# A change to a kernel

A Trainium2 kernel in raw Bass. Each change is traced through the code before it is run; then its result is given, and at the end why.

## The inputs

From the reference program:

~~~python
kernel_name = 'mk_flamingo_gated_d4_seqx_r8_c29ca9'
~~~

The reference program's inputs, by name, type and shape:

~~~text
x: float32 [16, 56, 256]
ctx_512: float32 [16, 1500, 64]
g_xattn: float32 [4]
g_ffn: float32 [4]
L0_xattn_Wq: float32 [256, 256]
L0_xattn_Wkv_expand: float32 [512, 64]
L0_xattn_Wout: float32 [256, 256]
L0_ffn_Wg: float32 [16, 256]
L0_ffn_W1: float32 [16, 176, 256]
L0_ffn_W2: float32 [16, 256, 176]
L0_ffn_W3: float32 [16, 176, 256]
L0_ffn_W1s: float32 [352, 256]
L0_ffn_W2s: float32 [256, 352]
L0_ffn_W3s: float32 [352, 256]
L1_xattn_Wq: float32 [2048, 256]
L1_xattn_w_kc_q: float32 [16, 128, 192]
L1_xattn_w_kc_kv: float32 [16, 128, 64]
L1_xattn_W_qr: float32 [16, 192, 64]
L1_xattn_W_kr: float32 [16, 64, 64]
L1_xattn_Wo: float32 [256, 2048]
L1_ffn_weight: float8_e4m3fn [256, 256]
L1_ffn_weight_scale: float32 []
L1_ffn_input_scale: bfloat16 []
L2_xattn_Wq: float32 [2048, 256]
L2_xattn_w_kc_q: float32 [16, 128, 192]
L2_xattn_w_kc_kv: float32 [16, 128, 64]
L2_xattn_W_qr: float32 [16, 192, 64]
L2_xattn_W_kr: float32 [16, 64, 64]
L2_xattn_Wo: float32 [256, 2048]
L2_ffn_router_w: float32 [256, 8]
L2_ffn_gate_w: float32 [8, 256, 512]
L2_ffn_up_w: float32 [8, 256, 512]
L2_ffn_down_w: float32 [8, 512, 256]
L3_xattn_Wq: float32 [2048, 256]
L3_xattn_w_kc_q: float32 [16, 128, 192]
L3_xattn_w_kc_kv: float32 [16, 128, 64]
L3_xattn_W_qr: float32 [16, 192, 64]
L3_xattn_W_kr: float32 [16, 64, 64]
L3_xattn_Wo: float32 [256, 2048]
L3_ffn_router_w: float32 [16, 256]
L3_ffn_expert_bias: float32 [16]
L3_ffn_gate_proj: float32 [16, 256, 224]
L3_ffn_up_proj: float32 [16, 256, 224]
L3_ffn_down_proj: float32 [16, 224, 256]
~~~

## The kernel

This version passes the check below. Parts that the changes do not touch are left out, as marked.

~~~python
from contextlib import ExitStack
import numpy as np
import concourse.bass as bass
from concourse import mybir
FP32 = mybir.dt.float32
F32R = mybir.dt.float32r
BF16 = mybir.dt.bfloat16
U8 = mybir.dt.uint8
I32 = mybir.dt.int32
ALU = mybir.AluOpType
ACT = mybir.ActivationFunctionType
AX = mybir.AxisListType
B, S, H, L, D = 16, 56, 256, 1500, 64
NH, K, CQ = 16, 128, 192
T = B * S
NT = T // 128
# ... lines 17 to 21 left out
SB = 500
NS = L // SB
CG = NC // NS
# ... lines 25 to 31 left out
PIECES = NS * NT
PARTS = ((0, 0), (0, 1), (1, 0))
E1, I1 = 8, 512
TILES = (T + E1 * 127) // 128
IC = I1 // 128
GATE, UP, DOWN = 0, KC * I1, 2 * KC * I1
EXPERT = DOWN + IC * H
class Count:
    def __init__(self, eng, sem):
        self.eng, self.sem, self.n = eng, sem, 0
    def mark(self, ins):
        self.n += 1
        ins.then_inc(self.sem, 1)
    def link(self, ins):
        self.mark(ins)
        self.eng.wait_ge(self.sem, self.n)
class Semaphores:
    EACH = 40
    def __init__(self, nc, stack):
        self.sets = [[stack.enter_context(nc.semaphore(f"set{i}_{n}")) for n in range(self.EACH)] for i in range(2)]
        self.used, self.turn = [0, 0], 0
    def start(self):
        self.turn = 1 - self.turn
        self.used[self.turn] = 0
    def take(self):
        n = self.used[self.turn]
        self.used[self.turn] = n + 1
        return self.sets[self.turn][n]
    def clear_earlier(self, sp):
        for sem in self.sets[1 - self.turn][:self.used[1 - self.turn]]:
            sp.sem_clear(sem)
class Stage:
    semaphores = None
    def __init__(self, nc, name):
        self.nc, self.name, self.stack, self.started = nc, name, ExitStack(), False
    def __enter__(self):
        self.stack.__enter__()
        return self
    def __exit__(self, *a):
        return self.stack.__exit__(*a)
    def sb(self, name, shape, dt=FP32, side=None):
        return self.stack.enter_context(self.nc.sbuf_tensor(f"{self.name}_{name}", shape, dt, side=side))
    def sem(self, name):
        if not self.started:
            self.started = True
            self.semaphores.start()
        return self.semaphores.take()
def from_first(eng, steps, step):
# ... lines 80 to 85 stand in the diff
        k0, v0 = G["k0"], G["v0"]
        with nc.Block() as block:
            @block.sync
            def _(sp):
                Stage.semaphores.clear_earlier(sp)
                for dst, src in ((G["x"][:, :, :], G["x_in"]), (G["ident"][:, :], G["ident_in"]),
                                 (G["gate"][:, 0:4], G["g_xattn"].broadcast_to([128, 4])),
                                 (G["gate"][:, 4:8], G["g_ffn"].broadcast_to([128, 4]))):
                    sp.dma_start(dst, src).then_inc(loaded, 16)
                sp.wait_ge(zeroed, 2)
                for u in range(2):
                    sp.dma_start(k0[64 * u:64 * u + 64, :, S * u:S * u + S],
                                 G["ctx0T"][:, HALF * u:HALF * u + HALF].rearrange("d (m s) -> d m s", s=S)
                                 ).then_inc(loaded, 16)
                    sp.dma_start(v0[64 * u:64 * u + S, :, D * u:D * u + D],
                                 G["ctx0N"][:, B // 2 * u:B // 2 * u + B // 2, :]).then_inc(loaded, 16)
            @block.gpsimd
            def _(pool):
                pool.memset(k0[:, :, :], 0.0).then_inc(zeroed, 1)
                pool.memset(v0[:, :, :], 0.0).then_inc(zeroed, 1)
            @block.scalar
            def _(act):
                act.wait_ge(loaded, 128)
                act.activation(G["tanh"][:, :], G["gate"][:, :], ACT.Tanh).then_inc(tanh_done, 1)
class Rotation:
    BANKS = (6, 7)
    ROWS = ((0, 120), (120, KP))
    def __init__(self, G, keep):
        self.G = G
        self.cosN, self.sinN = keep.sb("cosN", [KP, NC * D]), keep.sb("sinN", [KP, NC * D])
        self.cn = keep.sb("cn", [KP, 2, 2, NC * D])
        self.cm = G["xn"][0:KP].rearrange("p t h -> p (t h)")[:, 0:2 * NC * D].rearrange("p (b n) -> p b n", b=2)
        self.out_n, self.out_t = G["kvn_out"], G["kvt_out"]
    def start(self, st):
        self.cr = st.sb("cr", [KP, NC, 2, D])
        self.hi, self.lo = st.sb("hi", [128, 2, L], F32R), st.sb("lo", [128, 2, L], F32R)
        self.in_n = [st.sem(f"in_n{u}") for u in range(2)]
        self.sin_n, self.cos_n, self.sum_n, self.turned, self.hi_t, self.lo_t = (
            st.sem(n) for n in ("sin_n", "cos_n", "sum_n", "turned", "hi_t", "lo_t"))
    def ahead(self):
        for dst, src in ((self.cosN, "cosN"), (self.sinN, "sinN")):
            for a, z in self.ROWS:
                yield dst[a:z, :], self.G[src][a:z, :]
        for m in range(2):
            for a, z in self.ROWS:
                yield self.cn[a:z, m], self.pair(m, a, z)
    def pair(self, m, a, z):
        return self.G["ctxN"][2 * m:2 * m + 2, a:z].rearrange("b p n -> p b n")
# ... lines 134 to 166 left out
    def bank(self, m, g):
        return self.G["PS"][self.BANKS[(3 * m + g) % 2]]
    def turn(self, pe, m, g):
        pe.wait_ge(self.sum_n, 2 * m + 2)
        if 3 * m + g >= 2:
            pe.wait_ge(self.lo_t, 3 * m + g - 1)
        for c in range(CG):
            last = pe.transpose(self.bank(m, g)[:, KP * c:KP * c + KP],
                                self.cr[:, CG * g + c].rearrange("p b d -> p (b d)"), self.G["ident"][0:KP, 0:KP])
        last.then_inc(self.turned, 1)
    def turned_highs(self, act, m, g):
        if g == 0 and m >= 2:
            act.wait_ge(self.out_t[m % 2], m // 2 * 32)
        act.wait_ge(self.turned, 3 * m + g + 1)
        act.activation(self.hi[:, m % 2, SB * g:SB * g + SB], self.bank(m, g)[:, 0:SB],
                       ACT.Copy).then_inc(self.hi_t, 1)
    def turned_lows(self, dve, m, g):
        dve.wait_ge(self.hi_t, 3 * m + g + 1)
        o = slice(SB * g, SB * g + SB)
        dve.tensor_tensor(self.lo[:, m % 2, o], self.bank(m, g)[:, 0:SB], self.hi[:, m % 2, o].bitcast(FP32),
                          ALU.subtract).then_inc(self.lo_t, 1)
class FoldWeights:
    def __init__(self, G, st, l, side=None):
        HD = H // NH
        if l == 0:
            shapes = {"wq": [HD, NH, H], "wk": [HD, NH, D], "wv": [HD, NH, D], "wo": [HD, NH, H]}
        else:
            shapes = {"wqr": [D, NH, CQ], "wkr": [D, NH, D], "wc": [K, NH, CQ] if l == 2 else [CQH, 2, NH, K],
                      "wq": [K, NH, H], "wv": [K, NH, D], "wo": [K, NH, H]}
        self.tiles = {n: st.sb(n, shape, side=side) for n, shape in shapes.items()}
        self.sources = {n: G[f"L{l}_{n}"] for n in shapes}
        self.arrived = {n: G["weights_in"][n] for n in shapes}
        cut = ("wc", "wq", "wo") if l else ()
        self.pieces = [(n, a, z) for n, shape in shapes.items() for a, z in (
            ((0, shape[1] // 2), (shape[1] // 2, shape[1])) if n in cut else ((0, shape[1]),))]
        for n, _, _ in self.pieces:
            G["weights_expected"][n] += 16
        self.expected = dict(G["weights_expected"])
    def __getitem__(self, n):
        return self.tiles[n]
    def load_piece(self, sp, i):
        n, a, z = self.pieces[i]
        sp.dma_start(self.tiles[n][:, a:z, :], self.sources[n][:, a:z, :]).then_inc(self.arrived[n], 16)
    def load_one(self, sp, name):
        for i, piece in enumerate(self.pieces):
            if piece[0] == name:
                self.load_piece(sp, i)
    def load(self, sp):
        for i in range(len(self.pieces)):
            self.load_piece(sp, i)
# ... lines 217 to 223 stand in the diff
        ve, sd, r, t = (st.sb(n, [128, NT]) for n in ("ve", "sd", "r", "t"))
        xn = G["xn"]
        chain, var_ready, sqrt_done, xn_ready, tr_done, copied = (
            st.sem(n) for n in ("chain", "var_ready", "sqrt_done", "xn_ready", "tr_done", "copied"))
        with nc.Block() as block:
            @block.sync
            def _(sp):
                Stage.semaphores.clear_earlier(sp)
                if W:
                    W.load(sp)
                    for dst, src in G["ahead"]:
                        sp.dma_start(dst, src).then_inc(G["ahead_in"], 16)
                    for dst, src in G["tables"]:
                        sp.dma_start(dst, src).then_inc(G["tables_in"], 16)
            @block.vector
            def _(dve):
                c = Count(dve, chain)
                for i in range(NT):
                    c.mark(dve.bn_stats(stats[:, i, :], x[:, i, :]))
                for i in range(NT):
                    dve.wait_ge(chain, i + 1)
                    c.mark(dve.bn_aggr(mv[:, i, :], stats[:, i, :]))
                dve.wait_ge(chain, c.n)
                dve.tensor_scalar(ve[:, :], mv[:, :, 1], EPS, None, ALU.add).then_inc(var_ready, 1)
                dve.wait_ge(sqrt_done, 1)
                c.link(dve.reciprocal(r[:, :], sd[:, :]))
                c.link(dve.tensor_tensor(t[:, :], r[:, :], r[:, :], ALU.mult))
                c.link(dve.tensor_tensor(t[:, :], t[:, :], ve[:, :], ALU.mult))
                c.link(dve.tensor_scalar(t[:, :], t[:, :], -0.5, 1.5, ALU.mult, ALU.add))
                c.link(dve.tensor_tensor(r[:, :], r[:, :], t[:, :], ALU.mult))
                for i in range(NT):
                    dve.tensor_scalar(xn[:, i, :], x[:, i, :], mv[:, i, 0:1], r[:, i:i + 1],
                                      ALU.subtract, ALU.mult).then_inc(xn_ready, 1)
            @block.scalar
            def _(act):
                act.wait_ge(var_ready, 1)
                act.activation(sd[:, :], ve[:, :], ACT.Sqrt).then_inc(sqrt_done, 1)
                for i in range(NT):
                    act.wait_ge(tr_done, i + 1)
                    act.activation(xT[:, :, 128 * i:128 * i + 128],
# ... lines 264 to 269 stand in the diff
                        last = pe.transpose(PS[i][:, 128 * k:128 * k + 128], xn[:, i, 128 * k:128 * k + 128],
                                            ident[:, :])
                    last.then_inc(tr_done, 1)
def fold_small(nc, G, W, A, Bm):
    PS = G["PS"]
    wq, wk, wv, wo = (W[n] for n in ("wq", "wk", "wv", "wo"))
    with Stage(nc, "fold0") as st:
        a_ready, b_ready, a_done, b_done = (st.sem(n) for n in ("a_ready", "b_ready", "a_done", "b_done"))
        with nc.Block() as block:
            @block.sync
            def _(sp):
                Stage.semaphores.clear_earlier(sp)
            @block.tensor
            def _(pe):
                W.wait(pe)
                for g in range(4):
                    for h in range(4 * g, 4 * g + 4):
                        for k in range(KC):
                            o = (k * 4 + h % 4) * D
                            last = pe.matmul(PS[g][:, o:o + D], wq[:, h, 128 * k:128 * k + 128], wk[:, h, :],
                                             start=True, stop=True)
                    last.then_inc(a_ready, 1)
                for g in range(4):
                    for h in range(4 * g, 4 * g + 4):
                        o = h % 4 // 2 * H
                        last = pe.matmul(PS[4 + g][h % 2 * 64:h % 2 * 64 + 64, o:o + H], wv[:, h, :], wo[:, h, :],
                                         start=True, stop=True)
                    last.then_inc(b_ready, 1)
            @block.scalar
            def _(act):
                for g in range(4):
                    act.wait_ge(a_ready, g + 1)
                    act.activation(A[:, :, 4 * g:4 * g + 4, :],
                                   PS[g][:, :].rearrange("p (k h d) -> p k h d", k=KC, h=4),
                                   ACT.Copy).then_inc(a_done, 1)
            @block.vector
            def _(dve):
                for g in range(4):
                    dve.wait_ge(b_ready, g + 1)
                    dve.tensor_copy(Bm[:, 2 * g:2 * g + 2, :],
                                    PS[4 + g][:, :].rearrange("p (h n) -> p h n", h=2)).then_inc(b_done, 1)
def fold_latent(nc, G, l, W, A, Bm):
    PS = G["PS"]
    wq, wqr, wkr, wv, wo, wc = (W[n] for n in ("wq", "wqr", "wkr", "wv", "wo", "wc"))
    with Stage(nc, f"fold{l}") as st:
        M, Nn = st.sb("M", [K, NH, D]), st.sb("N", [CQH, 2, NH, D])
        n_ready, b_ready, m_ready, a_ready = (st.sem(n) for n in ("n_ready", "b_ready", "m_ready", "a_ready"))
        n_done, b_done, m_done, a_done = (st.sem(n) for n in ("n_done", "b_done", "m_done", "a_done"))
# ... lines 318 to 377 left out
        self.PS, self.W, self.A, self.Bm, self.four, self.two = G["PS"], W, A, Bm, four, two
# ... lines 379 to 404 left out
    def copy_keys(self, act, g):
        act.wait_ge(self.m_ready, g + 1)
        act.activation(self.M[:, 8 * g:8 * g + 8, :], self.PS[self.four[g]][:, :].rearrange("p (h d) -> p h d", h=8),
                       ACT.Copy).then_inc(self.m_done, 1)
    def values(self, pe, g):
        if g == 0:
            self.W.wait(pe, "wv", "wo")
        if g >= 2:
            pe.wait_ge(self.b_done, g - 1)
        for h in (2 * g, 2 * g + HH, 2 * g + 1, 2 * g + 1 + HH):
            o, r = h % 2 * H, h // HH * 64
            last = pe.matmul(self.PS[self.two[g % 2]][r:r + 64, o:o + H], self.W["wv"][:, h, :], self.W["wo"][:, h, :],
                             start=True, stop=True)
        last.then_inc(self.b_ready, 1)
    def copy_values(self, act, g):
        act.wait_ge(self.b_ready, g + 1)
        act.activation(self.Bm[:, 2 * g:2 * g + 2, :],
                       self.PS[self.two[g % 2]][:, :].rearrange("p (h n) -> p h n", h=2), ACT.Copy).then_inc(self.b_done, 1)
    def queries(self, pe, g):
        if g == 0:
            self.W.wait(pe, "wq")
            pe.wait_ge(self.m_done, 2)
        for h in range(4 * g, 4 * g + 4):
            for k in range(KC):
                o = (k * 4 + h % 4) * D
                last = pe.matmul(self.PS[self.four[g]][:, o:o + D], self.W["wq"][:, h, 128 * k:128 * k + 128],
                                 self.M[:, h, :], start=True, stop=True)
        last.then_inc(self.a_ready, 1)
    def copy_queries(self, act, g):
        act.wait_ge(self.a_ready, g + 1)
        act.activation(self.A[:, :, 4 * g:4 * g + 4, :],
                       self.PS[self.four[g]][:, :].rearrange("p (k h d) -> p k h d", k=KC, h=4),
                       ACT.Copy).then_inc(self.a_done, 1)
QUERY_GROUPS = [(2 * m + o, e) for e in range(2) for m in range(NP // 2) for o in range(2)]
HALF_STORES = NP // 2 * 16
def queries(nc, G, l, A, q_all):
    PS, xT = G["PS"], G["xT"]
    with Stage(nc, f"q{l}") as st:
        q_ready, hi_done, lo_done = (st.sem(n) for n in ("q_ready", "hi_done", "lo_done"))
        groups = QUERY_GROUPS
        with nc.Block() as block:
            @block.tensor
            def _(pe):
                for n, (p, e) in enumerate(groups):
                    if n >= 4:
                        pe.wait_ge(lo_done, 2 * (n - 3))
                    for k in range(KC):
                        last = pe.matmul(PS[n % 4][:, 0:HALF],
# ... lines 453 to 458 stand in the diff
    @block.sync
    def _(sp):
        Stage.semaphores.clear_earlier(sp)
        store_groups(sp, G, l, q_all, groups, lo_done)
def load_keys(sp, G, b):
    for half in range(2):
        sp.dma_start(G["kh"][64 * half:64 * half + 64, b % 4, :].bitcast(FP32),
                     G["kvt_hi"][b * D:b * D + D, :]).then_inc(G["qk_in"][b % 4], 16)
def load_queries(sp, G, b):
    for half in range(2):
        sp.dma_start(G["qt"][64 * half:64 * half + 64, b % 4, :].bitcast(FP32), G["q"][b][0:D, :]
                     ).then_inc(G["qk_in"][b % 4], 16)
def store_groups(sp, G, l, q_all, groups, lo_done):
    for b in range(2):
        load_keys(sp, G, b)
    for n in range(1, len(groups), 2):
        p, e = groups[n]
        sp.wait_ge(lo_done, 2 * n + 2)
        b0, c0 = B // 2 * e, 2 * (p - 1) * S
        sp.dma_start(G["q"][b0:b0 + B // 2, :, c0:c0 + 4 * S].rearrange("b p n -> p b n"),
                     q_all[:, b0:b0 + B // 2, 2 * (p - 1):2 * (p + 1), :].rearrange("p b h s -> p b (h s)").bitcast(FP32)
                     ).then_inc(G["q_out"][e], 16)
        if n == NP - 1:
            sp.wait_ge(G["q_out"][0], HALF_STORES * l)
            for b in range(2):
                load_queries(sp, G, b)
def split_queries(block, PS, q_all, groups, q_ready, hi_done, lo_done):
    def places(n, p, e, odd):
        src = PS[n % 4][64 * odd:64 * odd + 64, 0:HALF].rearrange("p (b s) -> p b s", s=S)
        b0 = B // 2 * e
        return src, q_all[0:64, b0:b0 + B // 2, 2 * p + odd, :], q_all[64:128, b0:b0 + B // 2, 2 * p + odd, :]
    @block.scalar
    def _(act):
        for n, (p, e) in enumerate(groups):
            act.wait_ge(q_ready, n + 1)
            for odd in range(2):
                src, hi, _ = places(n, p, e, odd)
                act.activation(hi, src, ACT.Copy).then_inc(hi_done, 1)
    @block.vector
    def _(dve):
        for n, (p, e) in enumerate(groups):
            dve.wait_ge(hi_done, 2 * n + 2)
            for odd in range(2):
                src, hi, lo = places(n, p, e, odd)
                dve.tensor_tensor(lo, src, hi.bitcast(FP32), ALU.subtract).then_inc(lo_done, 1)
def rotated_queries(nc, G, Q, N, q_all):
    PS, xT = G["PS"], G["xT"]
    with Stage(nc, "q2") as st:
        cos, sin = st.sb("cos", [CQH, 2, S]), st.sb("sin", [CQH, 2, S])
        tc, ts = st.sb("tc", [CQH, 4, 2, HALF]), st.sb("ts", [CQH, 2, 2, HALF])
        xh, xl = G["kh"][:, 2:2 + KC, 0:T], G["qt"]
        x_high, x_split = st.sem("x_high"), st.sem("x_split")
        tables, big_ready, mul_done, rot_done, q_ready, hi_done, lo_done = (
            st.sem(n) for n in ("tables", "big_ready", "mul_done", "rot_done", "q_ready", "hi_done", "lo_done"))
        units = [(p, e, odd) for p, e in QUERY_GROUPS for odd in range(2)]
        with nc.Block() as block:
            @block.sync
            def _(sp):
                Stage.semaphores.clear_earlier(sp)
                sp.dma_start(cos[:, :, :], G["cosQ"]).then_inc(tables, 16)
                sp.dma_start(sin[:, :, :], G["sinQ"]).then_inc(tables, 16)
                store_groups(sp, G, 2, q_all, [(p, e) for p, e, odd in units if not odd], lo_done)
            @block.tensor
            def _(pe):
                def big(u):
                    p, e, odd = units[u]
                    if u >= 2:
                        pe.wait_ge(mul_done, 4 * (u - 1))
                    for c in range(2):
                        for n in range(3 * KC):
                            k, (pq, px) = n // 3, PARTS[n % 3]
                            last = pe.matmul(PS[4 + u % 2 * 2 + c][0:CQH, 0:HALF],
                                             Q[:, pq, 2 * p + odd, k, CQH * c:CQH * c + CQH],
                                             xl[:, 2 + e, HALF * k:HALF * k + HALF] if px else xh[:, k, HALF * e:HALF * e + HALF],
                                             start=n == 0, stop=n == 3 * KC - 1)
                    last.then_inc(big_ready, 1)
                def small(g):
                    p, e, _ = units[2 * g]
                    if g >= 4:
                        pe.wait_ge(lo_done, 2 * (g - 3))
                    pe.wait_ge(rot_done, 2 * g + 2)
                    for c in range(2):
                        for odd in range(2):
                            last = pe.matmul(PS[g % 4][64 * odd:64 * odd + 64, 0:HALF], N[:, c, 2 * p + odd, :],
                                             tc[:, (2 * g + odd) % 4, c, :], start=c == 0, stop=c == 1)
                    last.then_inc(q_ready, 2)
                for g in range(len(units) // 2 + 1):
                    if g == 0 or g == NP:
                        pe.wait_ge(x_split, 1 + g // NP)
# ... lines 548 to 555 stand in the diff
                b0 = B // 2 * e
                return src, q_all[0:64, b0:b0 + B // 2, 2 * p + odd, :], q_all[64:128, b0:b0 + B // 2, 2 * p + odd, :]
            @block.scalar
            def _(act):
                act.activation(xh[:, :, :], xT[:, :, :], ACT.Copy).then_inc(x_high, 1)
                for g in range(len(units) // 2):
                    act.wait_ge(q_ready, 2 * g + 2)
                    for odd in range(2):
                        src, hi, _ = places(g, odd)
                        act.activation(hi, src, ACT.Copy).then_inc(hi_done, 1)
            @block.vector
            def _(dve):
                def lows(g):
                    dve.wait_ge(hi_done, 2 * g + 2)
                    for odd in range(2):
                        src, hi, lo = places(g, odd)
                        dve.tensor_tensor(lo, src, hi.bitcast(FP32), ALU.subtract).then_inc(lo_done, 1)
                dve.wait_ge(x_high, 1)
                for e in range(2):
                    at = slice(HALF * e, HALF * e + HALF)
                    dve.tensor_tensor(xl[:, 2 + e, :].rearrange("p (k n) -> p k n", k=KC), xT[:, :, at],
                                      xh[:, :, at].bitcast(FP32), ALU.subtract).then_inc(x_split, 1)
                dve.wait_ge(tables, 32)
                for u in range(len(units)):
                    dve.wait_ge(big_ready, u + 1)
                    if u >= 4:
                        dve.wait_ge(q_ready, u // 2 * 2 - 2)
                    if u >= 2:
                        dve.wait_ge(rot_done, u - 1)
                    for c in range(2):
                        src = PS[4 + u % 2 * 2 + c][0:CQH, 0:HALF].rearrange("p (b s) -> p b s", s=S)
                        for dst, tab in ((tc[:, u % 4, c, :], cos[:, c, :]), (ts[:, u % 2, 1 - c, :], sin[:, 1 - c, :])):
                            dve.tensor_tensor(dst.rearrange("p (b s) -> p b s", s=S), src,
                                              tab.unsqueeze(1).broadcast_to([CQH, B // 2, S]),
                                              ALU.mult).then_inc(mul_done, 1)
                    if u >= 5 and u % 2:
                        lows((u - 5) // 2)
                for g in (2, 1):
                    lows(len(units) // 2 - g)
            @block.gpsimd
            def _(pool):
                for u in range(len(units)):
                    pool.wait_ge(mul_done, 4 * u + 4)
                    pool.tensor_tensor(tc[:, u % 4], tc[:, u % 4], ts[:, u % 2], ALU.add).then_inc(rot_done, 1)
def short_queries(nc, G, A, q):
    PS, xT = G["PS"], G["xT"]
    with Stage(nc, "q0") as st:
        q_ready, even_done, odd_done = (st.sem(n) for n in ("q_ready", "even_done", "odd_done"))
# ... lines 604 to 635 left out
def attend_short(nc, G, rot, q, ctxT):
    PS, ident, k0, v0, mask = G["PS"], G["ident"], G["k0"], G["v0"], G["mask"]
# ... lines 638 to 640 left out
    with Stage(nc, "att0") as st:
# ... lines 642 to 654 left out
        with nc.Block() as block:
# ... lines 656 to 669 left out
            def _(pe):
# ... lines 671 to 680 left out
                def turn(m):
                    for g, (a, z) in enumerate(GROUPS):
# ... lines 683 to 685 left out
                        for t in range(a, z):
                            last = pe.transpose(PS[4 + g][:, 128 * (t - a):128 * (t - a) + 128],
                                                p[:, t].rearrange("p u k -> p (u k)"), ident[:, :])
# ... lines 689 to 788 left out
def attend_long(nc, G, l, ctxT):
    PS = G["PS"]
    with Stage(nc, f"att{l}") as st:
# ... lines 792 to 794 left out
        ql, sh, on = (st.sb(n, shape, F32R) for n, shape in (("ql", [128, 2, HALF]), ("sh", [128, 2, HALF]),
                                                             ("on", [128, KP])))
        ex = st.sb("ex", [KP, RING, 2, HALF])
        two, acc, one = st.sb("two", [KP, 3, 2, HALF]), st.sb("acc", [KP, 2, 2, HALF]), st.sb("one", [KP, 64])
# ... lines 799 to 831 left out
        with nc.Block() as block:
# ... lines 833 to 896 left out
            def _(pe):
                def products(s, u, e):
# ... lines 899 to 902 left out
                def score(s, b, u, part, first):
# ... lines 904 to 909 left out
                    for e in (first, 1 - first):
                        k, rhs = products(s, u, e)[part]
# ... lines 912 to 914 left out
                def maxima(bank, s, n, half):
                    t, c, rows = n // NS, n % NS, slice(64 * half, 64 * half + 64)
                    return pe.matmul(PS[bank][:, 0:SB], q[rows, s, 128 * t:128 * t + 128],
                                     kh[rows, s, SB * c:SB * c + SB], start=True, stop=True)
                def top_scores(s, b, n, half):
# ... lines 920 to 923 left out
                    maxima(6 + (PIECES * s + n) % 2, s, n, half).then_inc(mx_ready, 1)
                def turn(s, b):
                    pe.wait_ge(nm_ready, b + 1)
                    if not known(b, 2):
                        pe.wait_ge(sm_done, b - 1)
                    pe.matmul(PS[SUMMED][0:NT, 0:128], nm[:, s % 2, :], G["ident"][:, :],
                              start=True, stop=True).then_inc(nt_ready, 1)
                def weigh(s, b, u):
                    pe.wait_ge(exp_done, UNITS * b + u + 1)
                    if u == 0:
                        pe.wait_ge(v_in[s // 2], of_four(s, b, 32))
                        if not known(b, 1):
                            pe.wait_ge(cu_done, b)
                    for e in range(2):
                        last = pe.matmul(PS[WEIGHED][64 * e:64 * e + 64, 0:HALF], v[:, s // 2, u, s % 2, :],
                                         ex[:, u % RING, e, :], start=u == 0, stop=u == UNITS - 1)
                    last.then_inc(pv_done, 1)
                def sums_by_quarters(total):
                    for j in range(4):
                        n = HALF // 2 * (j % 2)
                        last = pe.matmul(PS[SUMMED][32 * j:32 * j + 32, 0:HALF // 2], one[:, 0:32],
                                         total[:, j // 2, n:n + HALF // 2], start=True, stop=True)
                    last.then_inc(sums_ready, 1)
                def sums(totals):
                    for n, total in enumerate(totals):
                        for e in range(2):
                            last = pe.matmul(PS[SUMMED][64 * e:64 * e + 64, 0:HALF], one[:, :], total[:, e, :],
                                             start=n == 0, stop=n == len(totals) - 1)
                    last.then_inc(sums_ready, 1)
                def batch(s, b, left):
                    for i in range(UNITS // 4):
                        half = 0
                        for place in range(17):
                            for ahead, n in pieces(i, place, left):
                                top_scores((s + ahead) % 4, b + ahead, n, half)
                                half = 1 - half
                            if place < 16:
                                score(s, b, 4 * i + place // 4, place % 4, half)
                        for u in range(4 * i, 4 * i + 4):
                            weigh(s, b, u)
                        if i == 0 and not known(b, 1):
                            pe.wait_ge(gathered, GATHERS * b)
                            pe.wait_ge(high_done, b + 1)
                            sums_by_quarters(acc[:, (s + 1) % 2])
                        if i == 1 and left:
                            turn((s + 1) % 4, b + 1)
                pe.wait_ge(qk_in[0], 64 + (l - 1) * B // 4 * 64)
                for t in range(NT):
                    if t >= 2:
                        pe.wait_ge(mx_done, NS * (t - 1))
# ... lines 974 to 988 stand in the diff
                    dve.wait_ge(mx_ready, PIECES * b + n + 1)
                    dve.tensor_reduce(top[:, s % 2, n // NS, n % NS:n % NS + 1], PS[6 + (PIECES * s + n) % 2][:, 0:SB],
                                      AX.X, ALU.max).then_inc(mx_done, 1)
                def shift(s, b):
                    dve.wait_ge(mx_done, PIECES * b + PIECES)
                    dve.tensor_reduce(nm[:, s % 2, :], top[:, s % 2], AX.X, ALU.max, negate=True).then_inc(nm_ready, 1)
                def pair(b, i):
                    dve.wait_ge(exp_done, UNITS * b + 4 * i + 4)
                    if not known(b, 1):
                        dve.wait_ge(gathered, GATHERS * b - GATHERS + 3 * i + 2)
                    dve.tensor_tensor(two[:, i], ex[:, 2], ex[:, 3], ALU.add).then_inc(paired, 1)
                def last_pair(b):
                    dve.wait_ge(exp_done, UNITS * b + UNITS - 2)
                    dve.wait_ge(gathered, GATHERS * b + 2)
                    dve.tensor_tensor(two[:, 0], ex[:, 0], ex[:, 1], ALU.add).then_inc(paired, 1)
                def invert(s, b):
                    dve.wait_ge(sum_in, 16 * b + 16)
                    if not known(b, 2):
                        dve.wait_ge(rs_out, 16 * b - 16)
                    dve.reciprocal(rout[:, s % 2, :], rin[:, s % 2, :]).then_inc(inverted, 1)
                def batch(s, b, left):
                    for i in range(UNITS // 4):
                        for place in range(17):
                            for ahead, n in pieces(i, place, left):
                                tops((s + ahead) % 4, b + ahead, n)
                        if i == 1 and left:
                            shift((s + 1) % 4, b + 1)
                        if i == ROUNDS - 1 and not known(b, 1):
                            invert(s + 1, b - 1)
                        if i == ROUNDS - 1 and not left:
                            last_pair(b)
                        pair(b, i)
                for t in range(NT):
                    dve.wait_ge(mx_ready, NS * t + NS)
                    a = t % 2 * NS * 512
                    scored = PS.all[:, a:a + NS * 512].rearrange("p (c k) -> p c k", c=NS)[:, :, 0:SB]
                    dve.tensor_reduce(nm[:, 0, t:t + 1], scored, AX.XY, ALU.max, negate=True).then_inc(mx_done, NS)
                dve.wait_ge(mx_done, PIECES)
                dve.engine_nop().then_inc(nm_ready, 1)
                for n in range(NT):
                    tops(1, 1, n)
                emit(dve, batch)
                dve.wait_ge(sums_ready, B)
                dve.wait_ge(placed, B - 2)
                dve.reciprocal(rsb[:, 1, :], PS[SUMMED][:, 0:HALF]).then_inc(last_inverted, 1)
                dve.wait_ge(last_inverted, 1)
                dve.wait_ge(pv_done, UNITS * B)
                dve.tensor_tensor(ctxT[:, :, (B - 1) * S:B * S], PS[WEIGHED][:, 0:HALF].rearrange("p (h s) -> p h s", s=S),
# ... lines 1037 to 1130 left out
def project_out(nc, G, l, Bm, ctxT, W=None):
    PS, x, xT, xn, ident = G["PS"], G["x"], G["xT"], G["xn"], G["ident"]
# ... lines 1133 to 1135 left out
    with Stage(nc, f"out{l}") as st:
# ... lines 1137 to 1140 left out
        with nc.Block() as block:
# ... lines 1142 to 1151 left out
            def _(pe):
                def turn(t):
                    pe.wait_ge(xn_ready, t + 1)
                    for k in range(KC):
                        last = pe.transpose(PS[t][:, 128 * k:128 * k + 128], xn[:, t, 128 * k:128 * k + 128], ident[:, :])
# ... lines 1157 to 1216 left out
class Routing:
    STEPS = (1, 2, 4, 8)
    def __init__(self, G, st, E, top, kind, rows):
        self.G, self.E, self.top, self.kind, self.rows = G, E, top, kind, rows
# ... lines 1221 to 1273 left out
    def turn(self, pe):
        pe.wait_ge(self.cleared, 4 if self.rows > self.E else 2)
        pe.wait_ge(self.comb_ready, 1)
        for t in range(NT):
            last = pe.transpose(self.G["PS"][self.BANKS[t // 4]][0:self.rows, t % 4 * 128:t % 4 * 128 + 128],
                                self.comb[:, t, :], self.G["ident"][:, :])
# ... lines 1280 to 1292 left out
def experts(nc, G, l, routing, chunks, group_rows, groups_per_expert, W):
    PS, xT, x, ident = G["PS"], G["xT"], G["x"], G["ident"]
    GU = 2 * KC * 128
    groups = 128 // group_rows
    with Stage(nc, f"moe{l}") as st:
# ... lines 1298 to 1327 left out
        with nc.Block() as block:
# ... lines 1329 to 1353 left out
            def _(pe):
# ... lines 1355 to 1390 left out
                for t in range(NT):
# ... lines 1392 to 1395 left out
                    for d in range(KC):
                        last = pe.transpose(PS[t % 4][:, 128 * d:128 * d + 128], oT[:, d, 128 * t:128 * t + 128],
                                            ident[:, :])
# ... lines 1399 to 1476 left out
def sorted_experts(nc, G, W, A, Bm):
    PS, xT, x, ident = G["PS"], G["xT"], G["x"], G["ident"]
    RINGW, RINGX = 3, 4
    XT, GATES, UPS, YS = 0, (1, 2), (3, 4), (5, 6)
    with Stage(nc, "sort") as st:
        before, tables, xn = G["count"], G["sort"], G["xn"]
# ... lines 1483 to 1486 left out
        over, tiles = st.sb("over", [128, E1, NT]), st.sb("tiles", [128, E1])
        sums, begin = st.sb("sums", [128, E1, E1]), st.sb("begin", [128, E1])
        pos, slot, slot_at = st.sb("pos", [128, NT, E1]), st.sb("slot", [128, NT]), st.sb("slot_at", [128, NT], I32)
        past, of, of_at = (st.sb("past", [128, TILES, E1 - 1]), st.sb("of", [128, TILES]),
                           st.sb("of_at", [128, TILES], I32))
# ... lines 1492 to 1513 left out
        with nc.Block() as block:
# ... lines 1515 to 1564 left out
            def _(pe):
# ... lines 1566 to 1577 left out
                def turn(i):
# ... lines 1579 to 1583 left out
                    for k in range(KC):
                        o = (i % 2 * KC + k) * 128
                        last = pe.transpose(PS[XT][:, o:o + 128], xr[:, i % RINGX, 128 * k:128 * k + 128], ident[:, :])
                    last.then_inc(x_turned, 1)
                def up(i):
# ... lines 1589 to 1594 left out
                    for m in range(IC):
                        for bank, o in ((GATES[i % 2], GATE), (UPS[i % 2], UP)):
                            for k in range(KC):
                                c = o + k * I1 + m * 128
                                last = pe.matmul(PS[bank][:, 128 * m:128 * m + 128], wu[:, i % RINGW, c:c + 128],
# ... lines 1600 to 1714 left out
def quantised_linear(nc, G, W, Q, N, Bm):
    PS, xT, x, xn, ident = G["PS"], G["xT"], G["x"], G["xn"], G["ident"]
    wq, wqr, wkr, wv, wo, wc = (W[n] for n in ("wq", "wqr", "wkr", "wv", "wo", "wc"))
    with Stage(nc, "fp8") as st:
# ... lines 1719 to 1733 left out
        with nc.Block() as block:
# ... lines 1735 to 1738 left out
            def _(pe):
# ... lines 1740 to 1765 left out
                def turn(t):
                    pe.wait_ge(xn_ready, t + 1)
                    for k in range(KC):
                        last = pe.transpose(of_tile(t)[:, 128 * k:128 * k + 128], xn[:, t, 128 * k:128 * k + 128],
                                            ident[:, :])
# ... lines 1771 to 1870 left out
def program(nc, G, out):
    with ExitStack() as stack:
# ... lines 1873 to 1898 left out
        G["ident"], G["gate"], G["tanh"] = sb("ident", [128, 128]), sb("gate", [128, 8]), sb("tanh", [128, 8])
        G["PS"] = Banks(stack.enter_context(nc.psum_tensor("banks", [128, 8 * 512], FP32)))
# ... lines 1901 to 1903 left out
        G["scattered"], G["y_back"] = (stack.enter_context(nc.semaphore(n)) for n in ("scattered", "y_back"))
        weights = ("wq", "wk", "wqr", "wkr", "wc", "wv", "wo")
        G["weights_in"] = {n: stack.enter_context(nc.semaphore(f"{n}_in")) for n in weights}
        G["weights_expected"] = dict.fromkeys(weights, 0)
        G["kvn_out"] = stack.enter_context(nc.semaphore("kvn_out"))
        G["kvt_out"] = [stack.enter_context(nc.semaphore(f"kvt_out{u}")) for u in range(2)]
        for l in range(4):
            attention(nc, G, l)
        feed_forward(nc, G, 3, None)
        with Stage(nc, "store") as st:
            stored = st.sem("stored")
            with nc.Block() as block:
                @block.sync
                def _(sp):
                    Stage.semaphores.clear_earlier(sp)
                    sp.dma_start(out, G["x"][:, :, :]).then_inc(stored, 16)
                    sp.wait_ge(stored, 16)
def feed_forward(nc, G, l, W, A=None, Bm=None):
    if l == 2:
        sorted_experts(nc, G, W, A, Bm)
    else:
        E, top, kind, rows, width = MOE[l]
        group_rows = np.gcd(width, 128).item()
        experts(nc, G, l, (E, top, kind, rows), CHUNKS[l], group_rows, width // group_rows, W)
def attention(nc, G, l):
    with Stage(nc, f"keep{l}") as keep:
        Bm = keep.sb("B", [128, NP, H])
        if l == 0:
            G["k0"], G["v0"] = keep.sb("k0", [128, B // 2, 2 * S]), keep.sb("v0", [128, B // 2, 2 * D])
            G["mask"] = keep.sb("mask", [128, NT, S])
            rot = Rotation(G, keep)
            G["ahead"] = [(G["mask"][:, :, :], G["mask0"]), *rot.ahead()]
            G["ahead_expected"] = 16 * len(G["ahead"])
            load_inputs(nc, G)
        else:
            G["kh"], G["qt"] = keep.sb("kh", [128, 4, L], F32R), keep.sb("qt", [128, 4, NH * S], F32R)
            G["top"], G["nm"] = keep.sb("top", [128, 2, NT, NS]), keep.sb("nm", [128, 2, NT])
            G["nmh"] = keep.sb("nmh", [NT, 2, 128], F32R)
        with Stage(nc, f"mats{l}") as st:
            if l == 2:
                Q, N = st.sb("Q", [128, 2, NH, KC, CQ], F32R), st.sb("N", [CQH, 2, NH, D])
            else:
                A = st.sb("A", [128, KC, NH, D])
            if l == 2:
                quantised_linear(nc, G, G["W2"], Q, N, Bm)
                G["weights2"].close()
            else:
                with Stage(nc, f"weights{l}") as weights:
# ... lines 1952 to 1958 stand in the diff
                        fold_latent(nc, G, l, W, A, Bm)
            if l == 0:
                q = st.sb("q", [128, B // 2, NH, S])
                short_queries(nc, G, A, q)
                with Stage(nc, f"ctx{l}") as ctx:
                    ctxT = ctx.sb("ctxT", [128, NP, T])
                    attend_short(nc, G, rot, q, ctxT)
                    project_out(nc, G, l, Bm, ctxT)
            else:
                q_all = st.sb("q", [128, B, NH, S], F32R)
                if l == 2:
                    rotated_queries(nc, G, Q, N, q_all)
                else:
                    queries(nc, G, l, A, q_all)
        if l:
            with Stage(nc, f"ctx{l}") as st:
                ctxT = st.sb("ctxT", [128, NP, T])
                attend_long(nc, G, l, ctxT)
                if l == 1:
                    early = Stage(nc, "weights2")
                    G["weights2"] = early.stack
                    G["W2"] = FoldWeights(G, early, 2, "right")
                project_out(nc, G, l, Bm, ctxT, G["W2"] if l == 1 else None)
def rope_tables(length, dim):
    inv = (1.0 / np.float32(10000.0) ** (np.arange(0, dim, 2, dtype=np.float32) / np.float32(dim))).astype(np.float32)
    f = np.arange(length, dtype=np.float32)[:, None] * inv[None, :]
    cos, sin = np.repeat(np.cos(f), 2, axis=-1), np.repeat(np.sin(f), 2, axis=-1)
    sign = np.where(np.arange(dim) < dim // 2, -1.0, 1.0).astype(np.float32)
    return cos, sin * sign
def laid_out(i):
    c = np.ascontiguousarray
    ctx = i["ctx_512"]
    def by_key(a):
        return c(a.reshape(B, NC, KP, D).transpose(0, 2, 1, 3).reshape(B, KP, NC * D))
    cos, sin = rope_tables(L, D)
    cosq, sinq = rope_tables(S, CQ)
    a = {
        "x_in": c(i["x"].reshape(NT, 128, H).transpose(1, 0, 2)),
        "ctxN": by_key(ctx),
        "cosN": by_key(np.broadcast_to(cos, (B, L, D)))[0], "sinN": by_key(np.broadcast_to(np.roll(sin, D // 2, axis=1), (B, L, D)))[0],
        "cosQ": c(cosq.T.reshape(2, CQH, S).transpose(1, 0, 2)), "sinQ": c(sinq.T.reshape(2, CQH, S).transpose(1, 0, 2)),
        "ctx0T": c(ctx[:, :S].transpose(2, 0, 1).reshape(D, T)), "ctx0N": c(ctx[:, :S].transpose(1, 0, 2)),
        "ident_in": np.eye(128, dtype=np.float32),
        "g_xattn": c(i["g_xattn"].reshape(1, 4)), "g_ffn": c(i["g_ffn"].reshape(1, 4)),
    }
    row = np.arange(NH * S).reshape(NT, 128).T % S
    a["mask0"] = np.where(np.arange(S) <= row[:, :, None], 0.0, np.finfo(np.float32).min).astype(np.float32)
    n = np.arange(128)
# ... lines 2007 to 2057 left out
    arrays, G = {}, {}
    for name, a in laid_out({k: np.asarray(v) for k, v in inputs.items()}).items():
        arrays[f"{name}_dram"] = a
        G[name] = nc.dram_tensor(f"{name}_dram", a.shape, mybir.dt.from_np(a.dtype), kind="ExternalInput").ap()
# ... lines 2062 to 2065 left out
~~~

## The check

Each version is built for the chip and then run in the instruction-level simulator with its race detector on. The run must end, and the outputs must be finite and agree with the reference within bounds. A version can fail by a data race, a semaphore race, a deadlock, NaN or inf, wrong values, a read of memory that it has not written, or a refusal by the build. The simulator fills memory that was never written with NaN and refuses most reads of bytes that still belong to an earlier tile. The race detector takes semaphore waits and drains, with what follows from them, as order. Queue order serves between TensorE's matmuls and transposes, except in the row-tile case below; on another engine it does not order a compute instruction's write after an earlier compute instruction's read, whatever the distance. It also counts as data races, when nothing orders them, two engines on one PSUM bank and 32-partition quadrant, reads included; two matmuls from different row tiles of one tiling mode into one bank and quadrant; and two Pool instructions in which different Q7 cores both read or both write the same 16 partitions, the cores being counted from each operand's start partition. A wait on an engine's compute instruction covers its earlier compute instructions. Most reads of SBUF or PSUM bytes last written under another tensor's name are refused, padding included.

## Change 1, to the kernel above

~~~diff
--- before.py
+++ after.py
@@ -80,6 +80,9 @@
     step(0, True)
     with eng.Fori(1, steps) as i:
         step(i, False)
+def keep_running(pe, G, bank, products):
+    for _ in range(products):
+        pe.matmul(bank[:, 0:128], G["ident"][:, :], G["ident"][:, :], start=True, stop=True)
 def load_inputs(nc, G):
     with Stage(nc, "load") as st:
         loaded, zeroed, tanh_done = st.sem("loaded"), st.sem("zeroed"), st.sem("tanh_done")
@@ -217,7 +220,7 @@
     def wait(self, pe, *names):
         for n in names or self.tiles:
             pe.wait_ge(self.arrived[n], self.expected[n])
-def normalise(nc, G, name, W=None):
+def normalise(nc, G, name, W=None, products=0):
     x, xT, PS, ident = G["x"], G["xT"], G["PS"], G["ident"]
     with Stage(nc, name) as st:
         stats, mv = st.sb("stats", [128, NT, 6]), st.sb("mv", [128, NT, 2])
@@ -264,6 +267,7 @@
                                    PS[i][:, 0:256].rearrange("p (k n) -> p k n", k=KC), ACT.Copy).then_inc(copied, 1)
             @block.tensor
             def _(pe):
+                keep_running(pe, G, PS[NT], products)
                 for i in range(NT):
                     pe.wait_ge(xn_ready, i + 1)
                     for k in range(KC):
@@ -453,6 +457,7 @@
                                          A[:, k, 2 * p:2 * p + 2, :].rearrange("p h d -> p (h d)"),
                                          xT[:, k, HALF * e:HALF * e + HALF], start=k == 0, stop=k == KC - 1)
                     last.then_inc(q_ready, 1)
+                keep_running(pe, G, PS[4], 20)
             split_queries(block, PS, q_all, groups, q_ready, hi_done, lo_done)
             store_queries(block, G, l, q_all, groups, lo_done)
 def store_queries(block, G, l, q_all, groups, lo_done):
@@ -548,8 +553,13 @@
                     if g < len(units) // 2:
                         big(2 * g)
                         big(2 * g + 1)
+                    if g == len(units) // 2:
+                        pe.wait_ge(lo_done, 2 * (g - 4))
+                        keep_running(pe, G, PS[(g - 1) % 4], 12)
                     if g:
                         small(g - 1)
+                pe.wait_ge(lo_done, len(units) - 6)
+                keep_running(pe, G, PS[(len(units) // 2 - 4) % 4], 16)
             def places(g, odd):
                 p, e, _ = units[2 * g + odd]
                 src = PS[g % 4][64 * odd:64 * odd + 64, 0:HALF].rearrange("p (b s) -> p b s", s=S)
@@ -974,15 +984,21 @@
                     for c in range(NS):
                         last = maxima(t % 2 * NS + c, 0, NS * t + c, (NS * t + c) % 2)
                     last.then_inc(mx_ready, NS)
+                    for n in range(4 if t < NT - 1 else 6):
+                        for half in range(2):
+                            maxima(6 + half, 0, NS * t, half)
                 turn(0, 0)
                 for n in range(NT):
                     top_scores(1, 1, n, n % 2)
+                    for half in range(2):
+                        maxima(half, 1, n, half)
                 pe.wait_ge(ones, 3)
                 emit(pe, batch)
                 pe.wait_ge(sm_done, B - 1)
                 pe.wait_ge(gathered, GATHERS * B - 3)
                 pe.wait_ge(paired, ROUNDS * B + 1)
                 sums([acc[:, 1], two[:, 2], two[:, 0]])
+                keep_running(pe, G, PS[0], 16)
             @block.vector
             def _(dve):
                 def tops(s, b, n):
@@ -1952,7 +1968,7 @@
                     W = FoldWeights(G, weights, l)
                     if l:
                         feed_forward(nc, G, l - 1, W, *((A, Bm) if l == 3 else ()))
-                    normalise(nc, G, f"norma{l}", None if l else W)
+                    normalise(nc, G, f"norma{l}", None if l else W, 20 if l == 1 else 0)
                     if l == 0:
                         fold_small(nc, G, W, A, Bm)
                     elif l == 1:
~~~

### Trace

1. Hunks in order.
   - New `keep_running`: plain FP32 matmuls of `G["ident"]` by itself into columns 0:128 of a bank, `start=True, stop=True`, no increment.
   - `normalise` gains `products`. PE runs that many into `PS[NT]` = `PS[7]` before its transposes.
   - `queries` (layers 1 and 3): 20 products into `PS[4]` after the groups.
   - `rotated_queries`: at the last trip, a wait on `lo_done` and 12 products. After the loop, another wait and 16 products.
   - `attend_long`: extra `maxima` calls into banks 6/7 in the first loop and into 0/1 in the `top_scores(1, 1, ...)` loop. 16 products into `PS[0]` after `sums`.
   - The call of `normalise` passes 20 for l == 1.

2. Operands of `keep_running`. The identity is [128, 128] FP32 in SBUF, loaded under `loaded` in the first stage, and `act.wait_ge(loaded, 128)` counts all eight DMAs there. The output is 128 partitions by 128 FP32 columns, 512 bytes, inside one 2 KiB bank. The Trainium skill's PSUM page says a `first_mm` matmul clears the written bits of its whole bank. So each bank used must have no open accumulation group; that is asked at each place below.

3. `normalise`, l == 1. Does anything else touch bank 7? The transposes write `PS[i]` for i in 0..6, and ACT reads `PS[i][:, 0:256]` for the same i. Bank 7 has no other printed user in this block. The matmuls carry no increment, so a later stage relies on PE queue order for its PE writes. A reader of a later PE result waits on a later PE instruction, which covers these. No wait count changes, and the positional call `normalise(nc, G, name, None, 20)` fits the signature.

4. `queries`. The groups write `PS[n % 4]`, banks 0 to 3, and `split_queries` reads `PS[n % 4]`. Bank 4 is outside that set. All groups there close with `stop=k == KC - 1` before the products start. Twenty full-array matmuls into bank 4 conflict with no printed access.

5. `rotated_queries`, last trip. There are 8 pairs by 2 halves by 2 = 32 units, so g runs 0..16. At g = 16 the wait is `lo_done >= 2 * 12 = 24` and the bank is (16-1) % 4 = 3. Bank 3's users are groups 3, 7, 11 and 15. Group 15 comes after the products through `small(15)`. Group 11 must be fully read: `lows(11)` brings `lo_done` to 24, and it first does `dve.wait_ge(hi_done, 24)`, so ACT's reads are covered too. The wait equals the one `small(15)` already has, `2 * (15 - 3)` = 24.
   - Can it be met? DVE runs `lows((u - 5) // 2)` at odd u, giving `lows(11)` at u = 27. That needs `big_ready` 28 (issued at g = 13) and `q_ready` 24 (from `small(11)`, g = 12). Both precede the wait. No cycle.
   - `small(15)` then starts its groups afresh with `start=c == 0`.

6. `rotated_queries`, after the loop. The wait is 32 - 6 = 26 and the bank is (16 - 4) % 4 = 0, last used by group 12. `lows(12)` makes `lo_done` 26 and waits for `hi_done` 26. Groups 13, 14 and 15 sit in banks 1, 2 and 3. `lows(12)` runs at u = 29, needing `q_ready` 26 from `small(12)`, issued at g = 13. An off-by-one here would have raced ACT or DVE; 26 is exact. The big products live in banks 4 to 7, out of reach.

7. `attend_long`, first loop. The real pieces go to bank `t % 2 * 3 + c`, banks 0 to 5. The extra calls are `maxima(6 + half, 0, NS * t, half)`, reading q columns 128t and keys 0:500 of slot 0, already covered by `qk_in[0]`. Bank 6 always gets rows 0:64 and bank 7 always rows 64:128. So among the extra calls no bank sees two row tiles. DVE's `scored` is `a : a + 1536` with a = 0 or 1536, ending at bank 5. `mx_ready` is raised only by the real pieces, so counts stay 21 after seven trips.

8. Is the handover from these to `top_scores(1, 1, n, n % 2)` ordered? n = 0 goes to bank 6 + 21 % 2 = 7 with rows 0:64, while the last extra call wrote bank 7 from rows 64:128. n = 1 goes to bank 6 with rows 64:128 after extras from rows 0:64. These are crossed row tiles on one bank and its quadrants, just the pattern the check names. `pe.wait_ge(nm_ready, 1)` in `turn` does not help: it follows `mx_done` 21, which follows the t = 6 `mx_ready`, raised before the last 12 extras. What stands between is `pe.matmul(PS[SUMMED][0:NT, 0:128], nm[:, s % 2, :], G["ident"][:, :], ...)`. Its K is 128 partitions, so it occupies every row group and is of another tiling mode than the 64-row pieces. Queue order serves from the extras to it, and from it to `top_scores`. The TensorE page also states that LDWEIGHTS can be pulled ahead only for non-conflicting row groups or the background buffer, and that matmuls complete in program order. The chain closes the crossing, provided the detector chains through a full-row matmul.

9. Extras in the second loop: `maxima(half, 1, n, half)`, bank 0 with rows 0:64, bank 1 with rows 64:128, n = 0..6. The earlier users of banks 0 and 1 were t even, c = 0 and 1, halves (3t) % 2 = 0 and (3t+1) % 2 = 1: the same row tiles. DVE's last reads of them are covered by `nm_ready`, since DVE waits `mx_done` 21 before the nop. Slot 1 data: the call follows `top_scores(1, 1, n, ...)`, which reads the same slot; its wait is in lines left out.
   - Next user is `score`, whose bank lines are left out. `for e in (first, 1 - first)` pairs e with a half; with bank 2·(u%2)+e the row tiles match the extras, but that mapping is unseen.
   - `SUMMED` is also unprinted. ACT or another engine reads `turn`'s result there during this loop, so it must not be 0 or 1.

10. End of `attend_long`: 16 products into `PS[0]`. PE has passed `weigh` for every unit of the last batch, each with `pe.wait_ge(exp_done, UNITS * b + u + 1)`, so every exponential's read of a score bank is behind. The product is full-row against 64-row scores, again another mode. DVE afterwards reads `PS[SUMMED]` and `PS[WEIGHED]`; the added code is safe if neither is bank 0, whose value is not printed. Eight banks divide naturally as four for scores, two for these, and 6/7 for the maxima.

11. SBUF operands of the extras. Later reloads of slots 0 and 1 of `kh` and `qt` must wait on later PE work, which covers these earlier reads. No buffer is added and no count changes, so space and the semaphore totals stand.

12. Weighing: no fault was found on printed lines. The riskiest access is the extra `maxima` into bank 7 from rows 64:128 ahead of `top_scores(1, 1, 0, 0)` from rows 0:64. It is closed by the K = 128 matmul in `turn(0, 0)`. The residual risk is a data race there, or at the unseen numbers of `SUMMED` and the score banks. The forecast is a pass.

Verdict before the run: it passes the check (chance of passing: 70 in 100).

### Result

The version failed with a data race.

~~~text
PsumBankConflict: PSUM bank conflict (core 0): PE WRITE(banks) and the earlier PE WRITE(banks) both use PSUM bank 7, partitions 0-31, and nothing orders them: the earlier instruction is PE instruction #1602 and engine PE is only synchronized with PE instructions through #1590. PSUM collision: two Tensor Engine matmuls from different row tiles (stationary operands at SBUF partitions 64 and 0, tiling mode 64x128) write the same PSUM bank quadrant (partitions 0-127 and 0-127) without ordering. The PE array runs different row tiles of one tiling mode concurrently; on trn2 this is NRT error 1004 (PSUM_COLLISION) at 4 or more fp32 columns per matmul and silently wrong sums at 1-2 columns.
Prior Instruction I-3445 :  PE Matmult out=[dt.float32@banks_set+3584:[[4096, 128], [1, 500]]] in=[dt.float32r@keep1_kh_set+384000:[[6000, 64], [1, 500]], dt.float32r@keep1_qt_set+230144:[[3584, 64], [1, 128]]] start_tensor_calc=True stop_tensor_calc=True tile_size=(64, 128) tile_position=(64, 0) 
Current Instruction I-3450 :  PE Matmult wait:S[set1_13]>=20 out=[dt.float32@banks_set+3584:[[4096, 128], [1, 500]]] in=[dt.float32r@keep1_kh_set+1500:[[6000, 64], [1, 500]], dt.float32r@keep1_qt_set+896:[[3584, 64], [1, 128]]] start_tensor_calc=True stop_tensor_calc=True tile_size=(64, 128) tile_position=(0, 0)  update:S[set1_12]++1
~~~

## Trying a fix

Step 8 names this pair: extra #1602 (t = 6, rows 64:128) and `top_scores(1, 1, 0, 0)` (rows 0:64) in bank 7. Its full-row `turn` matmul gives no order; synchronization reaches only #1590. A repair must give both writers one row tile per bank.

~~~diff
--- before.py
+++ after.py
@@ -987,5 +987,5 @@
                     for n in range(4 if t < NT - 1 else 6):
                         for half in range(2):
-                            maxima(6 + half, 0, NS * t, half)
+                            maxima(7 - half, 0, NS * t, half)
                 turn(0, 0)
                 for n in range(NT):
~~~

Extras now write bank 7 from rows 0:64 and bank 6 from rows 64:128, as `top_scores(1, 1, n, n % 2)` does from n = 0, where 21 + n alternates banks 7 and 6. Queue order then serves, and `mx_done` covers later uses. No count or space changes. The remaining risk is the left-out bank choice of `score`, after the extras in banks 0 and 1, and `SUMMED`; a mapping by e likely matches them. Chance of passing: 85 in 100.

The patched version passed the check.

The run confirms that matching row tiles clear the conflict under the check; the patched version was not run on a chip. It cures the fault, keeps every added product and adds no wait. "A repair must give both writers one row tile per bank" is too strong: a wait covering the last extra would also serve. The `score` mapping was a guess at left-out lines, and the wait in `top_scores` that should make `mx_done` cover later uses is left out too.

## Why change 1 failed

The deciding rule is in the check: queue order serves between TensorE's matmuls and transposes, except between two matmuls from different row tiles of one tiling mode into one bank and quadrant. Before the change the first loop wrote banks 0 to 5 alone, so `top_scores` met no earlier half-row writer of this loop in banks 6 and 7.

The PSUM page reports that writes from different row tiles of one tiling mode into one bank and quadrant at the same time collide (1004). Whether the full-row matmul between would keep them apart on silicon is not run.

The trace in hindsight. Step 8 went wrong. It named the exact pair and the failure of `nm_ready` to cover the extras, then closed on "Queue order serves from the extras to it, and from it to `top_scores`". That chain was assumed: across row tiles of one tiling mode in one bank and quadrant the check takes order from waits and drains, with what follows from them.

The TensorE page's in-order completion does not help either: the PSUM page still reports collisions between different row tiles.

Step 12 repeated the closure and rested the pass on it.

Step 10 argues from "another mode" for bank 0. The patched version keeps those lines, so the check accepts them, but their chip behaviour is not run. The arithmetic in steps 5, 6 and 7 holds when recounted.

To carry over. When matmuls that use part of the rows are added on PE, compare their row tile with that of the matmuls before and after them in the same bank and quadrant. If the row tiles differ within one tiling mode, look for a semaphore wait or a drain that orders the later matmul after the earlier one; the full-row matmul between them gave no order here.
